# Four-layer graph neural network stack with normalisation over 128 graphs

A Trainium2 kernel in raw Bass, and a series of changes to it. Each change is traced through the code, then its result is given.

The kernel runs four graph layers over 128 graphs of 128 nodes and 64 features, four graphs to a group, with `x` held in SBUF. In layer 0, PE forms a product per graph and splits it over degree slots with one-hot matmuls into `bank[0]` and `bank[1]`. DVE adds the clipped slots into `acc`, Pool joins the halves into `hm`, PE transposes and multiplies the sum, and DVE adds the update to `x`. ACT evacuates most PSUM banks and prepares the next group's adjacency, ranks, degrees and padding while the current group runs. Each engine has its own unrolled or `Fori` stream, and counting semaphores such as `s_hi`, `s_T`, `s_hmT` and `s_np` order every shared buffer and PSUM bank.

## The inputs

The reference program's inputs, by name, type and shape:

~~~text
x: float32 [128, 128, 64]
adj: float32 [128, 128, 128]
nodemask: float32 [128, 128]
L0_gnn_W1: float32 [128, 192]
L0_gnn_b1: float32 [192]
L0_gnn_W2: float32 [192, 64]
L0_gnn_b2: float32 [64]
L1_gnn_W0: float32 [64, 128]
L1_gnn_b0: float32 [128]
L1_gnn_W1: float32 [128, 128]
L1_gnn_b1: float32 [128]
L1_gnn_W2: float32 [128, 128]
L1_gnn_b2: float32 [128]
L1_gnn_Wout: float32 [128, 64]
L1_gnn_bout: float32 [64]
L2_gnn_weight: float32 [64, 64]
L2_gnn_bias: float32 [64]
L2_gnn_gamma: float32 [64]
L2_gnn_beta: float32 [64]
L3_gnn_t: float32 []
L3_gnn_W1: float32 [128, 64]
L3_gnn_b1: float32 [64]
L3_gnn_W2: float32 [64, 64]
L3_gnn_b2: float32 [64]
L3_gnn_E1: float32 [128, 64]
L3_gnn_be1: float32 [64]
L3_gnn_E2: float32 [64, 1]
L3_gnn_be2: float32 [1]
~~~

## The kernel

This version passes the check below. Parts that the changes do not touch are left out, as marked.

~~~python
import concourse.bass as bass
from concourse import mybir
from contextlib import ExitStack
F32 = mybir.dt.float32
F16 = mybir.dt.float16
I32 = mybir.dt.int32
ALU = mybir.AluOpType
ACT = mybir.ActivationFunctionType
AX = mybir.AxisListType
def gnn_stack_kernel(nc, a, out):
    B, N, F = a["x"].shape
    H = a["L0_gnn_W2"].shape[0]
    D1 = a["L1_gnn_W0"].shape[1]
    GS = 4
    NG = B // GS
    NI = NG // 2
    SC = 4
    EPS = 1e-5
    KEY = 257.0
    XC = 512
    NXC = B * F // XC
    GX = XC // F
    ctx = ExitStack()
    with ctx:
        def sb(name, shape, dt=F32):
            return ctx.enter_context(nc.sbuf_tensor(name, shape, dt))
        def sem(name):
            return ctx.enter_context(nc.semaphore(name))
# ... lines 29 to 83 left out
        h0 = sb("h0", [N, GS * F])
        hT0 = sb("hT0", [F + 1, 2, GS * N])
        ac32 = sb("ac32", [N, 2, 2 * H])
        ac_hi = sb("ac_hi", [N, 4, 2 * H], F16)
# ... lines 88 to 92 left out
        hn = sb("hn", [N, 2, (GS + 1) * F])
        hT = hT0
        msg = adj_in
        hid = sb("hid", [N, 2, GS * N])
# ... lines 97 to 101 left out
        bank = [ctx.enter_context(nc.psum_tensor(f"bank{n}", [N, 512], F32)) for n in range(8)]
# ... lines 103 to 143 left out
        ALL_W = 16 * len(loads)
        def load_adj(eng, g, p):
            eng.dma_start(adj_in[:, p, :].rearrange("i (b j) -> i b j", j=N), adj_v[:, ds(GS * g, GS), :])\
               .then_inc(s_adj[p], 16)
        def layernorm_std(act, n):
# ... lines 149 to 160 left out
            dve.wait_ge(s_lnstep, 2 * n)
            v.tensor_tensor(var[:, :], var[:, :], dif[:, :], ALU.add).then_inc(s_var64, 1)
            dve.wait_ge(s_std, n)
            v.reciprocal(rstd[:, :], std[:, :]).then_inc(s_rstd, 1)
            dve.wait_ge(s_rstd, n)
            v.scalar_tensor_tensor(out=nmr[:, :], in0=msum[:, :], scalar=-0.5, in1=rstd[:, :],
                                   op0=ALU.mult, op1=ALU.mult).then_inc(s_ln, 1)
        def stats(b):
            return nc.vector.bn_stats(bn6[:, ds(b, 1), :].rearrange("p a t -> p (a t)"), x[:, ds(b * F, F)])
        with nc.Block() as block:
            @block.sync
            def _(sp):
                load_adj(sp, 0, 0)
                for n in range(4):
                    sp.dma_start(x3[:, 32 * n:32 * n + 32, :], x_v[:, 32 * n:32 * n + 32, :]).then_inc(s_x[n], 16)
                load_adj(sp, 1, 1)
            @block.gpsimd
            def _(pool):
                g = nc.gpsimd
                g.memset(ident[:, :], 0.0)
                g.memset(ident16[:, :], 0.0)
                g.memset(rankw[:, :], 1.0).then_inc(s_pstep, 1)
                pool.wait_ge(s_pstep, 1)
                for m in (ident, ident16):
                    g.affine_select(out=m[:, :], in_=m[:, :], compare_op=ALU.not_equal, fill=1.0,
                                    base=0, pattern=[[-1, N]], channel_multiplier=1)
                g.affine_select(out=rankw[:, :], in_=rankw[:, :], compare_op=ALU.is_ge, fill=0.0,
                                base=0, pattern=[[1, N]], channel_multiplier=-1).then_inc(s_pstep, 1)
                pool.wait_ge(s_pstep, 2)
                g.affine_select(out=rankw[:, :], in_=rankw[:, :], compare_op=ALU.not_equal, fill=KEY,
                                base=0, pattern=[[-1, N]], channel_multiplier=1)
                g.memset(ones16[:, :], 1.0)
                g.memset(ones[:, :], 1.0)
                g.memset(eps_col[:, :], EPS)
                g.memset(hn[:, :, 0:F], 0.0)
                g.iota(key_i[:, :], pattern=[[SC, N // SC + 1]], base=int(KEY), channel_multiplier=0)\
                 .then_inc(s_const, 1)
                pool.wait_ge(s_wmax, 1)
                g.partition_all_reduce(wmax_all[:, :], wmax[:, :], N, bass.bass_isa.ReduceOp.max)\
                 .then_inc(s_wall, 1)
            @block.scalar
            def _(act):
                for dst, src in loads:
                    act.dma_start(dst, src).then_inc(s_w, 16)
                act.wait_ge(s_const, 1)
                layernorm_std(act, 1)
            @block.tensor
            def _(pe):
                pe.wait_ge(s_const, 1)
                pe.wait_ge(s_w, ALL_W)
                nc.tensor.transpose(bank[0][:, 0:N], nm_in[:, :], ident[:, :]).then_inc(s_nmT, 1)
                pe.wait_ge(s_nm, 1)
                nc.tensor.matmul(bank[1][:, 0:B], ones[:, :], nm[:, :], start=True, stop=True).then_inc(s_cnt, 1)
            @block.vector
            def _(dve):
                v = nc.vector
                steps = [0]
                def settled(ins):
                    steps[0] += 1
                    ins.then_inc(s_vstep, 1)
                    dve.wait_ge(s_vstep, steps[0])
                v.memset(wmax[:, :], 0.0)
                v.memset(hT0[F:F + 1, :, :], 1.0)
                v.memset(wac[F:F + 1, H:2 * H], 0.0)
                dve.wait_ge(s_w, ALL_W)
                settled(v.tensor_tensor(wac[0:F, 0:H], w1a[:, :], w1b[:, :], ALU.add))
                v.tensor_copy(wac[0:F, H:2 * H], w1b[:, :])
                settled(v.tensor_scalar(wac[:, 0:H], wac[:, 0:H], -1.0, None, ALU.mult))
                v.tensor_reduce(wmax[0:F + 1, :], wac[:, :], AX.X, ALU.max, apply_absolute_value=True)\
                 .then_inc(s_wmax, 1)
                dve.wait_ge(s_nmT, 1)
                v.tensor_copy(nm[:, :], bank[0][:, 0:B]).then_inc(s_nm, 1)
                dve.wait_ge(s_cnt, 1)
                settled(v.tensor_reduce(cnt_col[:, :], bank[1][:, 0:B], AX.X, ALU.add))
                v.reciprocal(rcnt[:, :], cnt_col[:, :])
                dve.wait_ge(s_wall, 1)
                settled(v.tensor_scalar(wmax_all[:, :], wmax_all[:, :], 2.0 ** -60, None, ALU.max))
                settled(v.tensor_scalar(wexp[:, :].bitcast(I32), wmax_all[:, :].bitcast(I32), 0x7F800000, None,
                                        ALU.bitwise_and))
                v.tensor_scalar(unscale[:, :], wexp[:, :], -(2.0 ** -8), None, ALU.mult)
                settled(v.reciprocal(wscale[:, :], wexp[:, :]))
                settled(v.tensor_scalar(wscale[:, :], wscale[:, :], 2.0 ** 8, None, ALU.mult))
                settled(v.tensor_scalar(wac[:, :], wac[:, :], wscale[0:F + 1, :], None, ALU.mult))
                dve.wait_ge(s_const, 1)
                v.tensor_copy(slot_key[:, :], key_i[:, :])
                for n in range(4):
                    dve.wait_ge(s_x[n], 16)
                    with dve.Fori(0, 4) as j:
                        for e in range(8):
                            last = stats(32 * n + 8 * j + e)
                        last.then_inc(s_bn, 1)
                dve.wait_ge(s_bn, 16)
                layernorm_scales(dve, 1)
        s_adjTp = sem("adj_transposed")
        s_sg = sem("sign_made")
        s_mask = sem("mask_made")
        s_rank = sem("ranks_made")
        s_rs = sem("ranks_copied")
        s_deg = sem("degree_row_copied")
        s_nop = sem("slot_count_step")
        s_n = sem("slot_counts_ready")
        s_np = sem("padding_counted")
        s_npad = sem("padding_copied")
        s_h = sem("h_normalised")
        s_hTp = sem("h_transposed")
        s_hT = sem("h_transpose_copied")
        s_AC = sem("AC_product_made")
        s_hi = sem("AC_high_part_made")
        s_lo = sem("AC_low_part_made")
        s_acc0 = sem("sum_initialised")
        s_G = sem("onehot_chunk_made")
        s_dA = sem("edges_in_bank0")
        s_dB = sem("edges_in_bank1")
        s_fA = sem("bank0_summed")
        s_fB = sem("bank1_summed")
        s_hm = sem("neighbour_sum_ready")
        s_T = sem("sum_transposed")
        s_hmT = sem("sum_transpose_copied")
        s_W2 = sem("layer0_update_made")
        s_x0 = sem("x_updated_layer0")
        s_bn0 = sem("layer1_stats_made")
        pT, pU = bank[6][:, 0:2 * N], bank[7][:, 0:F]
        pA3, pDeg, pH, pAC, pPad = bank[3], bank[4], bank[5], bank[2], bank[4]
        def known(v):
            return isinstance(v, int)
        def pe_adj(pe, g, p, use):
            pe.wait_ge(s_adj[p], use * 16 + 16)
            pe.wait_ge(s_rs, g)
            for q in range(GS):
                last = nc.tensor.transpose(pA3[:, q * N:(q + 1) * N], adj_in[:, p, q * N:(q + 1) * N], ident[:, :])
            last.then_inc(s_adjTp, 1)
        def pe_rank(pe, g, p):
            pe.wait_ge(s_mask, g + 1)
            pe.wait_ge(s_npad, g)
            pe.wait_ge(s_h, g + 1)
            pe.wait_ge(s_hT, g)
            nc.tensor.matmul(pA3[:, :], rankw[:, :], mask[:, p, :], start=True, stop=True)
            nc.tensor.matmul(pDeg[0:1, :], ones16[:, 0:1], mask[:, p, :], start=True, stop=True)
            nc.tensor.matmul(pDeg[F:F + 1, :], ones16[:, 0:1], mask[:, p, :], start=True, stop=True)\
              .then_inc(s_rank, 1)
            for q in range(GS):
                last = nc.tensor.transpose(pH[0:F, q * N:(q + 1) * N], h0[:, q * F:(q + 1) * F], ident[:, :])
            last.then_inc(s_hTp, 1)
        def pe_pad(pe, g, p):
            pe.wait_ge(s_n, g + 1)
            pe.wait_ge(s_deg, g + 1)
            nc.tensor.matmul(pPad[:, 0:GS], ones16[0:1, :], neg_slots[0:1, :], start=True, stop=False)
            for q in range(GS):
                last = nc.tensor.matmul(pPad[:, q:q + 1], mask[:, p, q * N:(q + 1) * N], ones16[:, 0:1],
                                        start=False, stop=(q == GS - 1))
            last.then_inc(s_np, 1)
        def pe_ac(pe, b, g, p, q):
            pe.wait_ge(s_hT, g + 1)
            pe.wait_ge(s_hi, b)
            nc.tensor.matmul(pAC[:, 0:2 * H], hT0[:, p, q * N:(q + 1) * N], wac[:, :], start=True, stop=True)\
              .then_inc(s_AC, 1)
        def pe_transpose_sum(pe, b, par):
            pe.wait_ge(s_hm, b + 1)
            pe.wait_ge(s_hmT, b)
            nc.tensor.transpose(pT[:, 0:N], hm[:, par, 0:N], ident[:, :])
            nc.tensor.transpose(pT[0:H - N, N:2 * N], hm[:, par, N:H], ident[:, :]).then_inc(s_T, 1)
        def pe_update(pe, b, g, p, q):
            pe.wait_ge(s_hmT, b + 1)
            pe.wait_ge(s_deg, g + 1)
            pe.wait_ge(s_x0, b)
            nc.tensor.matmul(pU, hmTa[:, q % 2, :], w2a[:, :], start=True, stop=False)
            nc.tensor.matmul(pU, hmTb[:, p, q * N:(q + 1) * N], w2b[:, :], start=False, stop=True).then_inc(s_W2, 1)
        def pe_slots(pe, b, g, q, cnt, prev):
            pe.wait_ge(s_lo, b + 1)
            pe.wait_ge(s_n, g + 1)
            n = pe.value_load(chunks[0:1, ds(b, 1)], min_val=2, max_val=N // SC)
            with pe.Fori(0, n) as c:
                pe.reg_mov(prev, cnt)
                pe.reg_add(cnt, cnt, 1)
                for half, (ps, free, done) in enumerate(((bank[0], s_fA, s_dA), (bank[1], s_fB, s_dB))):
                    pe.wait_ge(free, prev)
                    for k, part in enumerate((ac_hi, ac_lo)):
                        nc.tensor.matmul(ps[:, 0:2 * H].rearrange("p (t h) -> p t h", t=2), ident16[:, :],
                                         part[:, q, 0:H].unsqueeze(1).broadcast_to([N, 2, H]),
                                         start=(k == 0), stop=False)
                    if half == 0:
                        pe.wait_ge(s_G, cnt)
                    for t in range(2):
                        hot = onehot[:, ds(c * (SC * N) + (2 * half + t) * N, N)]
                        for k, part in enumerate((ac_hi, ac_lo)):
                            last = nc.tensor.matmul(ps[:, t * H:(t + 1) * H], hot, part[:, q, H:2 * H],
                                                    start=False, stop=(k == 1 and t == 1))
                    last.then_inc(done, 1)
        def around(i, body, *more):
            for u in range(2):
                g = 2 * i + u
                for q in range(GS):
                    nxt = None if known(g) and g == NG - 1 else g + 1
                    body(8 * i + 4 * u + q, g, u, q, nxt, 1 - u, i if u == 0 else i + 1)
        def all_iterations(eng, body):
            around(0, body)
            with eng.Fori(1, NI - 1) as i:
                around(i, body)
            around(NI - 1, body)
        def group_of(b, g, u, q, back):
            r = q - back
            if 0 <= r < GS:
                return g, u, r
            return (g - 1, 1 - u, r + GS) if r < 0 else (g + 1, 1 - u, r - GS)
        def act_adj(act, g, p):
            act.wait_ge(s_adjTp, g + 1)
            nc.scalar.activation(adjT[:, ds(g * (GS * N), GS * N)], pA3[:, :], ACT.Copy)
            nc.scalar.activation(sgn[:, :], pA3[:, :], ACT.Sign).then_inc(s_sg, 1)
            act.wait_ge(s_sg, g + 1)
            nc.scalar.activation(mask[:, p, :], sgn[:, :], ACT.Relu).then_inc(s_mask, 1)
            act.wait_ge(s_hTp, g)
            for q in range(GS):
                last = nc.scalar.activation(h0[:, q * F:(q + 1) * F], x[:, ds((g * GS + q) * F, F)], ACT.Relu,
                                            bias=nmr[:, ds(g * GS + q, 1)], scale=rstd[:, ds(g * GS + q, 1)])
            last.then_inc(s_h, 1)
        def act_rank(act, g, p):
            act.wait_ge(s_rank, g + 1)
            for t in range(SC):
                last = nc.scalar.activation(rs[:, p, :, t, :], pA3[:, :].rearrange("p (q j) -> p q j", q=GS),
                                            ACT.Copy, bias=-float(t))
            last.then_inc(s_rs, 1)
            act.wait_ge(s_hTp, g + 1)
            nc.scalar.activation(hT0[0:F, p, :], pH[0:F, :], ACT.Copy).then_inc(s_hT, 1)
        def act_pad(act, g, p):
            act.wait_ge(s_np, g + 1)
            nc.scalar.activation(neg_pad[:, p, :], pPad[:, 0:GS], ACT.Copy, scale=0.5).then_inc(s_npad, 1)
        def act_degrees(act, g, p, updates):
            act.wait_ge(s_rank, g + 1)
            if updates is not None:
                act.wait_ge(s_W2, updates)
            nc.scalar.activation(hmTb[F:F + 1, p, :], pDeg[F:F + 1, :], ACT.Copy).then_inc(s_deg, 1)
        def act_ac(act, b, q):
            act.wait_ge(s_AC, b + 1)
            if not (known(b) and b < 2):
                act.wait_ge(s_lo, b - 1)
                act.wait_ge(s_acc0, b - 1)
            nc.scalar.activation(ac32[:, q % 2, :], pAC[:, 0:2 * H], ACT.Copy)
            nc.scalar.activation(ac_hi[:, q, :], pAC[:, 0:2 * H], ACT.Copy).then_inc(s_hi, 1)
        def act_init(act, b, g, p, q):
            act.wait_ge(s_npad, g + 1)
            act.wait_ge(s_hi, b + 1)
            if not (known(b) and b < 4):
                act.wait_ge(s_hm, b - 3)
            nc.scalar.activation(acc[:, q, :].rearrange("p (t h) -> p t h", t=2),
                                 ac32[:, q % 2, 0:H].unsqueeze(1).broadcast_to([N, 2, H]), ACT.Relu,
                                 scale=neg_pad[:, p, q:q + 1]).then_inc(s_acc0, 1)
        def act_sum(act, b, p, q):
            act.wait_ge(s_T, b + 1)
            nc.scalar.activation(hmTa[:, q % 2, :], pT[:, 0:N], ACT.Copy, scale=unscale[:, 0:1])
            nc.scalar.activation(hmTb[0:H - N, p, q * N:(q + 1) * N], pT[0:H - N, N:2 * N], ACT.Copy,
                                 scale=unscale[0:H - N, 0:1]).then_inc(s_hmT, 1)
        def dve_counts(dve, g):
            dve.wait_ge(s_rank, g + 1)
            nc.vector.tensor_reduce(maxdeg[:, :], pDeg[0:1, :].rearrange("p (q j) -> p q j", q=GS), AX.X, ALU.max)\
              .then_inc(s_nop, 1)
            dve.wait_ge(s_nop, 3 * g + 1)
            nc.vector.tensor_scalar(maxdeg_i[:, :], maxdeg[:, :], float(SC + 1), float(SC - 1), ALU.max, ALU.add)\
              .then_inc(s_nop, 1)
            dve.wait_ge(s_nop, 3 * g + 2)
            nc.vector.tensor_scalar(chunks[:, ds(g * GS, GS)], maxdeg_i[:, :], 2, None, ALU.arith_shift_right)\
              .then_inc(s_nop, 1)
            dve.wait_ge(s_nop, 3 * g + 3)
            if not (known(g) and g == 0):
                dve.wait_ge(s_np, g)
            nc.vector.tensor_scalar(neg_slots[:, :], chunks[:, ds(g * GS, GS)], -float(SC), None, ALU.mult)\
              .then_inc(s_n, 1)
        def dve_onehot(p, q, c):
            nc.vector.tensor_scalar(onehot[:, ds(c * (SC * N), SC * N)],
                                    rs[:, p, q, :, :].rearrange("p t j -> p (t j)"),
                                    slot_key[:, ds(c, 1)], None, ALU.is_equal).then_inc(s_G, 1)
        def dve_slots(dve, b, g, u, q, cnt, prev):
            dve.wait_ge(s_acc0, b + 1)
            dve.wait_ge(s_n, g + 1)
            n = dve.value_load(chunks[0:1, ds(b, 1)], min_val=2, max_val=N // SC)
            def chunk():
                a2 = acc[:, q, :]
                dve.wait_ge(s_dA, cnt)
                dve.wait_ge(s_fB, prev)
                nc.vector.scalar_tensor_tensor(out=a2, in0=bank[0][:, 0:2 * H], scalar=0.0, in1=a2,
                                               op0=ALU.min, op1=ALU.add).then_inc(s_fA, 1)
                dve.wait_ge(s_dB, cnt)
                dve.wait_ge(s_fA, cnt)
                nc.vector.scalar_tensor_tensor(out=a2, in0=bank[1][:, 0:2 * H], scalar=0.0, in1=a2,
                                               op0=ALU.min, op1=ALU.add).then_inc(s_fB, 1)
            with dve.Fori(0, n - 1) as c:
                dve.reg_mov(prev, cnt)
                dve.reg_add(cnt, cnt, 1)
                dve_onehot(u, q, c + 1)
                chunk()
            dve.reg_mov(prev, cnt)
            dve.reg_add(cnt, cnt, 1)
            if not (known(b) and b == B - 1):
                g1, p1, q1 = group_of(b, g, u, q, -1)
                dve.wait_ge(s_rs, g1 + 1)
                dve_onehot(p1, q1, 0)
            chunk()
        def dve_update(dve, b):
            xb = x[:, ds(b * F, F)]
            dve.wait_ge(s_x0, b)
            dve.wait_ge(s_W2, b + 1)
            nc.vector.tensor_tensor(xb, pU, xb, ALU.add).then_inc(s_x0, 1)
            if not (known(b) and b == 0):
                stats(b - 1)
        def pool_low(pool, b, q):
            pool.wait_ge(s_hi, b + 1)
            nc.gpsimd.tensor_tensor(ac_lo[:, q, :], ac32[:, q % 2, :], ac_hi[:, q, :], ALU.subtract)\
              .then_inc(s_lo, 1)
        def pool_sum(pool, b, g, q, total):
            pool.wait_ge(s_n, g + 1)
            n = pool.value_load(chunks[0:1, ds(b, 1)], min_val=2, max_val=N // SC)
            pool.reg_add(total, total, n)
            pool.wait_ge(s_fB, total)
            nc.gpsimd.tensor_tensor(hm[:, q % 2, :], acc[:, q, 0:H], acc[:, q, H:2 * H], ALU.add).then_inc(s_hm, 1)
        with nc.Block() as block:
            @block.sync
            def _(sp):
                with sp.Fori(1, NI) as i:
                    for p in range(2):
                        sp.wait_ge(s_adjTp, 2 * i + p - 1)
                        load_adj(sp, 2 * i + p, p)
            @block.tensor
            def _(pe):
                cnt, prev = pe.alloc_register("pe_chunk"), pe.alloc_register("pe_chunk_before")
                pe.reg_mov(cnt, 0)
                pe_adj(pe, 0, 0, 0)
                pe_rank(pe, 0, 0)
                pe_pad(pe, 0, 0)
                pe_ac(pe, 0, 0, 0, 0)
                pe_ac(pe, 1, 0, 0, 1)
                def step(b, g, u, q, nxt, p, use):
                    if nxt is not None:
                        if q == 0:
                            pe_adj(pe, nxt, p, use)
                        if q == 1:
                            pe_rank(pe, nxt, p)
                        if q == 3:
                            pe_pad(pe, nxt, p)
                    if not (known(b) and b + 2 >= B):
                        pe_ac(pe, b + 2, *group_of(b, g, u, q, -2))
                    if not (known(b) and b < 2):
                        pe_transpose_sum(pe, b - 2, q % 2)
                    if not (known(b) and b < 3):
                        pe_update(pe, b - 3, *group_of(b, g, u, q, 3))
                    pe_slots(pe, b, g, q, cnt, prev)
                all_iterations(pe, step)
                pe_transpose_sum(pe, B - 2, 0)
                pe_update(pe, B - 3, NG - 1, 1, 1)
                pe_transpose_sum(pe, B - 1, 1)
                pe_update(pe, B - 2, NG - 1, 1, 2)
                pe_update(pe, B - 1, NG - 1, 1, 3)
            @block.scalar
            def _(act):
                act_adj(act, 0, 0)
                act_rank(act, 0, 0)
                act_degrees(act, 0, 0, None)
                act_pad(act, 0, 0)
                act_ac(act, 0, 0)
                act_ac(act, 1, 1)
                act_init(act, 0, 0, 0, 0)
                def step(b, g, u, q, nxt, p, use):
                    if nxt is not None:
                        if q == 0:
                            act_adj(act, nxt, p)
                        if q == 1:
                            act_rank(act, nxt, p)
                        if q == 3:
                            act_degrees(act, nxt, p, None if known(nxt) and nxt < 2 else GS * nxt - GS)
                    if not (known(b) and b + 2 >= B):
                        act_ac(act, b + 2, (q + 2) % GS)
                    if not (known(b) and b < 2):
                        act_sum(act, b - 2, *group_of(b, g, u, q, 2)[1:])
                    if nxt is not None and q == 3:
                        act_pad(act, nxt, p)
                    if not (known(b) and b + 1 >= B):
                        act_init(act, b + 1, *group_of(b, g, u, q, -1))
                all_iterations(act, step)
                act_sum(act, B - 2, 1, 2)
                act_sum(act, B - 1, 1, 3)
            @block.vector
            def _(dve):
                cnt, prev = dve.alloc_register("dve_chunk"), dve.alloc_register("dve_chunk_before")
                dve.reg_mov(cnt, 0)
                dve_counts(dve, 0)
                dve.wait_ge(s_rs, 1)
                dve_onehot(0, 0, 0)
                def step(b, g, u, q, nxt, p, use):
                    if nxt is not None and q == 2:
                        dve_counts(dve, nxt)
                    dve_slots(dve, b, g, u, q, cnt, prev)
                    if not (known(b) and b < 3):
                        dve_update(dve, b - 3)
                all_iterations(dve, step)
                for b in range(B - 3, B):
                    dve_update(dve, b)
                dve.wait_ge(s_x0, B)
                stats(B - 1).then_inc(s_bn0, 1)
            @block.gpsimd
            def _(pool):
                total = pool.alloc_register("pool_chunks")
                pool.reg_mov(total, 0)
                pool_low(pool, 0, 0)
                pool_low(pool, 1, 1)
                def step(b, g, u, q, nxt, p, use):
                    if not (known(b) and b + 2 >= B):
                        pool_low(pool, b + 2, (q + 2) % GS)
                    pool_sum(pool, b, g, q, total)
                all_iterations(pool, step)
        s_hn1 = [sem(f"l1_h_normalised{u}") for u in range(2)]
        s_p1 = [sem(f"l1_stage_done{u}") for u in range(2)]
        s_c1 = [sem(f"l1_stage_copied{u}") for u in range(2)]
        s_t1 = [sem(f"l1_update_step{u}") for u in range(2)]
        s_bn1 = sem("layer2_stats_made")
        ST = 8
        def norm_graph(s_done, u, b, q, last):
            ins = nc.scalar.activation(hn[:, u, (q + 1) * F:(q + 2) * F], x[:, ds((b + q) * F, F)], ACT.Relu,
                                       bias=nmr[:, ds(b + q, 1)], scale=rstd[:, ds(b + q, 1)])
            if last:
                ins.then_inc(s_done, 1)
        def grp(u, i):
            return 2 * i + u
        with nc.Block() as block:
            @block.tensor
            def _(pe):
                turn = [pe.alloc_register(f"l1_turn{u}") for u in range(2)]
                for u in range(2):
                    pe.reg_mov(turn[u], 1)
                with pe.Fori(0, NI) as i:
                    for st in range(ST):
                        for u in range(2):
                            ps = bank[4 * u + (st % 2)]
                            b0 = GS * grp(u, i)
                            pe.wait_ge(s_c1[u], ST * i + st)
                            if st == 0:
                                pe.wait_ge(s_hn1[u], turn[u])
                                pe.reg_add(turn[u], turn[u], 1)
                            for q in range(GS):
                                cols = slice(q * N, (q + 1) * N)
                                if st == 0:
                                    last = nc.tensor.transpose(ps[0:F, cols], hn[:, u, (q + 1) * F:(q + 2) * F], ident[:, :])
                                elif st == 1:
                                    last = nc.tensor.matmul(ps[:, cols], hT[:, u, cols], l1w0[:, :], start=True, stop=True)
                                elif st in (2, 4, 6):
                                    last = nc.tensor.matmul(ps[:, cols], msg[:, u, cols],
                                                            adjT[:, ds((b0 + q) * N, N)], start=True, stop=True)
                                elif st in (3, 5):
                                    w = l1w1 if st == 3 else l1w2
                                    last = nc.tensor.matmul(ps[:, cols], hid[:, u, cols], w[:, :], start=True, stop=True)
                                else:
                                    last = nc.tensor.matmul(ps[:, q * F:(q + 1) * F], hid[:, u, cols], l1wo[:, :],
                                                            start=True, stop=True)
                            last.then_inc(s_p1[u], 1)
            @block.scalar
            def _(act):
                layernorm_std(act, 2)
                act.wait_ge(s_ln, 2)
                for u in range(2):
                    for q in range(GS):
                        norm_graph(s_hn1[u], u, GS * u, q, q == GS - 1)
                def group_pair(i, more):
                    for st in range(ST):
                        for u in range(2):
                            if st in (0, 2, 4, 6):
                                act.wait_ge(s_p1[u], ST * i + st + 1)
                            ps = bank[4 * u + (st % 2)]
                            if st == 0:
                                nc.scalar.activation(hT[0:F, u, :], ps[0:F, :], ACT.Copy).then_inc(s_c1[u], 1)
                            elif st in (2, 4, 6):
                                nc.scalar.activation(hid[:, u, :], ps[:, :], ACT.Relu).then_inc(s_c1[u], 1)
                            elif more:
                                q = st // 2
                                norm_graph(s_hn1[u], u, GS * grp(u, i + 1), q, q == GS - 1)
                with act.Fori(0, NI - 1) as i:
                    group_pair(i, True)
                group_pair(NI - 1, False)
            @block.vector
            def _(dve):
                dve.wait_ge(s_bn0, 1)
                layernorm_scales(dve, 2)
                def group_pair(i):
                    for st in (1, 3, 5):
                        for u in range(2):
                            ps = bank[4 * u + (st % 2)]
                            dve.wait_ge(s_p1[u], ST * i + st + 1)
                            if st == 1:
                                nc.vector.tensor_copy(msg[:, u, :], ps[:, :]).then_inc(s_c1[u], 1)
                            else:
                                bias = l1b1 if st == 3 else l1b2
                                nc.vector.tensor_tensor(
                                    msg[:, u, :].rearrange("p (q d) -> p q d", q=GS),
                                    ps[:, :].rearrange("p (q d) -> p q d", q=GS),
                                    bias[:, :].unsqueeze(1).broadcast_to([N, GS, D1]), ALU.add).then_inc(s_c1[u], 1)
                    for u in range(2):
                        ps = bank[4 * u + 1]
                        b0 = GS * grp(u, i)
                        up3 = upd[:, u, :].rearrange("p (q f) -> p q f", q=GS)
# ... lines 656 to 679 left out
        with nc.Block() as block:
            @block.tensor
            def _(pe):
                with pe.Fori(0, NI) as i:
                    for st in range(2):
                        for u in range(2):
                            ps = bank[4 * u + st]
                            b0 = GS * grp(u, i)
                            pe.wait_ge(s_c2[u], 2 * i + st)
                            if st == 0:
                                pe.wait_ge(s_hn2[u], i + 1)
                            for q in range(GS):
                                cols = slice(q * N, (q + 1) * N)
                                if st == 0:
                                    hq = hn[:, u, (q + 1) * F:(q + 2) * F]
                                    nc.tensor.matmul(ps[0:F, cols], hq, adjT[:, ds((b0 + q) * N, N)],
                                                     start=True, stop=False)
                                    last = nc.tensor.matmul(ps[0:F, cols], hq, ident[:, :], start=False, stop=True)
                                else:
                                    last = nc.tensor.matmul(ps[:, q * F:(q + 1) * F], hT[:, u, cols], l2w[:, :],
                                                            start=True, stop=True)
                            last.then_inc(s_p2[u], 1)
            @block.scalar
            def _(act):
                layernorm_std(act, 3)
                act.wait_ge(s_ln, 3)
                for u in range(2):
                    for q in range(GS):
                        norm_graph(s_hn2[u], u, GS * u, q, q == GS - 1)
                def group_pair(i, more):
                    if more:
                        for u in range(2):
                            act.wait_ge(s_p2[u], 2 * i + 1)
                            for q in range(GS):
                                norm_graph(s_hn2[u], u, GS * grp(u, i + 1), q, q == GS - 1)
                    for u in range(2):
                        b0 = GS * grp(u, i)
                        act.wait_ge(s_p2[u], 2 * i + 2)
                        nc.scalar.activation(y[:, ds(b0 * F, GS * F)], bank[4 * u + 1][:, 0:GS * F], ACT.Copy)
                        act.wait_ge(s_n2[u], i)
                        nc.scalar.activation(upd[:, u, :], bank[4 * u + 1][:, 0:GS * F], ACT.Square)\
                          .then_inc(s_c2[u], 1)
                with act.Fori(0, NI - 1) as i:
                    group_pair(i, True)
                group_pair(NI - 1, False)
            @block.vector
            def _(dve):
                dve.wait_ge(s_bn1, NI)
                layernorm_scales(dve, 3)
                with dve.Fori(0, NI) as i:
                    for u in range(2):
                        dve.wait_ge(s_p2[u], 2 * i + 1)
                        nc.vector.tensor_copy(hT[0:F, u, :], bank[4 * u][0:F, :]).then_inc(s_c2[u], 1)
                    for u in range(2):
                        dve.wait_ge(s_c2[u], 2 * i + 2)
                        nc.vector.tensor_reduce(ss[:, ds(GS * grp(u, i), GS)],
                                                upd[:, u, :].rearrange("p (q f) -> p q f", q=GS), AX.X, ALU.add)\
                          .then_inc(s_n2[u], 1)
# ... lines 738 to 753 left out
        def yc(c):
            return y[:, ds(c * XC, XC)]
# ... lines 756 to 761 left out
        with nc.Block() as block:
            @block.tensor
            def _(pe):
                def add(ps, k, src, ready, done, first, last):
                    pe.wait_ge(ready, k + 1)
                    nc.tensor.matmul(ps[:, :], ones[:, :], src, start=first, stop=last).then_inc(done, 1)
                for ps, off, ready, done in ((bank[0], 0, s_ym, s_yms), (bank[1], 2, s_dm, s_dms)):
                    add(ps, 0, tmp[:, off, :], ready, done, True, False)
                    for k in range(1, NXC):
                        add(ps, k, tmp[:, off + k % 2, :], ready, done, False, k == NXC - 1)
            @block.vector
            def _(dve):
# ... lines 774 to 785 left out
                settled(v.tensor_reduce(stat[:, 0, :], bank[0][:, :].rearrange("p (g f) -> p f g", f=F), AX.X, ALU.add))
                v.tensor_scalar(stat[:, 1, :], stat[:, 0, :], rcnt[:, :], None, ALU.mult).then_inc(s_mean, 1)
                dve.wait_ge(s_mean, 1)
                with dve.Fori(0, NXC) as c:
# ... lines 790 to 810 left out
            def _(act):
                act.activation(ss[:, :], ss[:, :], ACT.Sqrt).then_inc(s_nrm, 1)
                for c in range(NXC):
                    act.wait_ge(s_d, c + 1)
                    if c >= 2:
                        act.wait_ge(s_dms, c - 1)
                    act.activation(tmp[:, 2 + c % 2, :], yc(c), ACT.Square).then_inc(s_dq, 1)
                act.wait_ge(s_vb, 5)
                act.activation(stat[:, 4, :], stat[:, 3, :], ACT.Sqrt, bias=eps_col[:, 0:1]).then_inc(s_var, 1)
                layernorm_std(act, 4)
            @block.gpsimd
            def _(pool):
                g = nc.gpsimd
                for c in range(NXC):
                    pool.wait_ge(s_y, c + 1)
                    if c >= 2:
                        pool.wait_ge(s_yms, c - 1)
                    g.tensor_tensor(g3(tmp[:, c % 2, :]), g3(yc(c)), per_graph(nm, c), ALU.mult).then_inc(s_ym, 1)
                for c in range(NXC):
                    pool.wait_ge(s_dq, c + 1)
                    t = g3(tmp[:, 2 + c % 2, :])
                    g.tensor_tensor(t, t, per_graph(nm, c), ALU.mult).then_inc(s_dm, 1)
                with pool.Fori(0, NXC) as c:
                    pool.wait_ge(s_ya, c + 1)
                    g.tensor_tensor(g3(yc(c)), g3(yc(c)), per_feature(beta[:, :]), ALU.add).then_inc(s_yb, 1)
                    pool.wait_ge(s_yb, c + 1)
                    g.tensor_tensor(g3(yc(c)), g3(yc(c)), per_graph(nm, c), ALU.mult).then_inc(s_yc, 1)
# ... lines 838 to 841 left out
        with nc.Block() as block:
            @block.tensor
            def _(pe):
                with pe.Fori(0, NI) as i:
                    for st in range(3):
                        for u in range(2):
                            ps = bank[4 * u + st]
                            b0 = GS * grp(u, i)
                            pe.wait_ge(s_c3[u], 3 * i + st)
                            if st == 0:
                                pe.wait_ge(s_hn3[u], i + 1)
                                for q in range(GS):
                                    cols = slice(q * N, (q + 1) * N)
                                    hq = hn[:, u, (q + 1) * F:(q + 2) * F]
                                    nc.tensor.matmul(ps[:, cols], hn[:, u, q * F:(q + 2) * F],
                                                     adjT[:, ds((b0 + q) * N, N)], start=True, stop=True)
                                    last = nc.tensor.transpose(ps[0:F, cols], hq, ident[:, :])
                            elif st == 1:
                                last = nc.tensor.matmul(ps[0:F, :], l3w1[:, :], msg[:, u, :], start=True, stop=True)
                            else:
                                for q in range(GS):
                                    cols = slice(q * N, (q + 1) * N)
                                    last = nc.tensor.matmul(ps[:, q * F:(q + 1) * F], hT[:, u, cols], l3w2[:, :],
                                                            start=True, stop=True)
                            last.then_inc(s_p3[u], 1)
            @block.scalar
            def _(act):
                nc.scalar.activation(std[:, 0:1], eps_col[:, 0:1], ACT.Tanh)
                act.wait_ge(s_ln, 4)
                for u in range(2):
                    for q in range(GS):
                        norm_graph(s_hn3[u], u, GS * u, q, q == GS - 1)
                def group_pair(i, more):
                    for u in range(2):
                        act.wait_ge(s_p3[u], 3 * i + 2)
                        nc.scalar.activation(hT[0:F, u, :], bank[4 * u + 1][0:F, :], ACT.Tanh, bias=l3b1[:, 0:1])\
                          .then_inc(s_c3[u], 1)
                        if more:
                            for q in range(GS):
                                norm_graph(s_hn3[u], u, GS * grp(u, i + 1), q, q == GS - 1)
                with act.Fori(0, NI - 1) as i:
                    group_pair(i, True)
                group_pair(NI - 1, False)
            @block.vector
            def _(dve):
                with dve.Fori(0, NI) as i:
                    for u in range(2):
                        dve.wait_ge(s_p3[u], 3 * i + 1)
                        nc.vector.tensor_copy(msg[:, u, :], bank[4 * u][:, :]).then_inc(s_c3[u], 1)
                    for u in range(2):
                        dve.wait_ge(s_p3[u], 3 * i + 3)
                        dve.wait_ge(s_out[u], 16 * i)
                        nc.vector.tensor_tensor(upd[:, u, :], bank[4 * u + 2][:, 0:GS * F],
                                                x[:, ds(GS * grp(u, i) * F, GS * F)], ALU.add).then_inc(s_c3[u], 1)
            @block.sync
            def _(sp):
                with sp.Fori(0, NI) as i:
                    for u in range(2):
                        sp.wait_ge(s_c3[u], 3 * i + 3)
                        sp.dma_start(out_v[:, ds(GS * grp(u, i), GS), :],
                                     upd[:, u, :].rearrange("p (q f) -> p q f", q=GS)).then_inc(s_out[u], 16)
                for u in range(2):
                    sp.wait_ge(s_out[u], 16 * NI)
_INS = ["x", "adj", "nodemask", "L0_gnn_W1", "L0_gnn_b1", "L0_gnn_W2", "L0_gnn_b2",
# ... lines 906 to 908 left out
_OUTS = [((128, 128, 64), "float32")]
def kernel(**inputs):
# ... lines 911 to 916 left out
    for name in _INS:
        v = _np.ascontiguousarray(inputs[name])
        arrays[f"in_{name}_dram"] = v
        args[name] = nc.dram_tensor(f"in_{name}_dram", v.shape, _mybir.dt.from_np(v.dtype), kind="ExternalInput").ap()
    outs = [nc.dram_tensor(f"out_{i}_dram", s, _mybir.dt.from_np(_np.dtype(d)), kind="ExternalOutput").ap()
# ... lines 922 to 926 left out
~~~

## The check

Each version is built for the chip and then run in the instruction-level simulator with its race detector on. The run must end, and the outputs must be finite and agree with the reference within bounds. A version can fail by a data race (a PSUM bank conflict among them), a semaphore race, a deadlock, NaN or inf, wrong values, a read of memory that it has not written, or a refusal by the build. The simulator fills memory that was never written with NaN and refuses most reads of bytes that still belong to an earlier tile.

## Change 1, to the kernel above

~~~diff
--- before.py
+++ after.py
@@ -279,8 +279,8 @@
         s_W2 = sem("layer0_update_made")
         s_x0 = sem("x_updated_layer0")
         s_bn0 = sem("layer1_stats_made")
-        pT, pU = bank[6][:, 0:2 * N], bank[7][:, 0:F]
-        pA3, pDeg, pH, pAC, pPad = bank[3], bank[4], bank[5], bank[2], bank[4]
+        pT, pU = bank[6][:, 0:2 * N], bank[6][:, 2 * N:2 * N + F]
+        pA3, pDeg, pH, pAC, pPad = bank[3], bank[4], bank[5], bank[2], bank[7]
         def known(v):
             return isinstance(v, int)
         def pe_adj(pe, g, p, use):
@@ -291,7 +291,8 @@
             last.then_inc(s_adjTp, 1)
         def pe_rank(pe, g, p):
             pe.wait_ge(s_mask, g + 1)
-            pe.wait_ge(s_npad, g)
+            pe.wait_ge(s_deg, g)
+            pe.wait_ge(s_n, g)
             pe.wait_ge(s_h, g + 1)
             pe.wait_ge(s_hT, g)
             nc.tensor.matmul(pA3[:, :], rankw[:, :], mask[:, p, :], start=True, stop=True)
@@ -303,7 +304,7 @@
             last.then_inc(s_hTp, 1)
         def pe_pad(pe, g, p):
             pe.wait_ge(s_n, g + 1)
-            pe.wait_ge(s_deg, g + 1)
+            pe.wait_ge(s_npad, g)
             nc.tensor.matmul(pPad[:, 0:GS], ones16[0:1, :], neg_slots[0:1, :], start=True, stop=False)
             for q in range(GS):
                 last = nc.tensor.matmul(pPad[:, q:q + 1], mask[:, p, q * N:(q + 1) * N], ones16[:, 0:1],
@@ -381,11 +382,9 @@
             last.then_inc(s_rs, 1)
             act.wait_ge(s_hTp, g + 1)
             nc.scalar.activation(hT0[0:F, p, :], pH[0:F, :], ACT.Copy).then_inc(s_hT, 1)
-        def act_pad(act, g, p):
+        def act_pad(act, g, p, updates):
             act.wait_ge(s_np, g + 1)
             nc.scalar.activation(neg_pad[:, p, :], pPad[:, 0:GS], ACT.Copy, scale=0.5).then_inc(s_npad, 1)
-        def act_degrees(act, g, p, updates):
-            act.wait_ge(s_rank, g + 1)
             if updates is not None:
                 act.wait_ge(s_W2, updates)
             nc.scalar.activation(hmTb[F:F + 1, p, :], pDeg[F:F + 1, :], ACT.Copy).then_inc(s_deg, 1)
@@ -512,8 +511,7 @@
             def _(act):
                 act_adj(act, 0, 0)
                 act_rank(act, 0, 0)
-                act_degrees(act, 0, 0, None)
-                act_pad(act, 0, 0)
+                act_pad(act, 0, 0, None)
                 act_ac(act, 0, 0)
                 act_ac(act, 1, 1)
                 act_init(act, 0, 0, 0, 0)
@@ -523,14 +521,12 @@
                             act_adj(act, nxt, p)
                         if q == 1:
                             act_rank(act, nxt, p)
-                        if q == 3:
-                            act_degrees(act, nxt, p, None if known(nxt) and nxt < 2 else GS * nxt - GS)
                     if not (known(b) and b + 2 >= B):
                         act_ac(act, b + 2, (q + 2) % GS)
                     if not (known(b) and b < 2):
                         act_sum(act, b - 2, *group_of(b, g, u, q, 2)[1:])
                     if nxt is not None and q == 3:
-                        act_pad(act, nxt, p)
+                        act_pad(act, nxt, p, None if known(nxt) and nxt < 2 else GS * nxt - GS)
                     if not (known(b) and b + 1 >= B):
                         act_init(act, b + 1, *group_of(b, g, u, q, -1))
                 all_iterations(act, step)
~~~

The change moves `pU` into `bank[6]` beside `pT` and `pPad` into `bank[7]`, merges `act_degrees` into `act_pad`, and replaces waits in `pe_rank` and `pe_pad`. Two things are to be checked: whether PE, ACT and DVE accesses to `pT` and `pU` in `bank[6]` are kept apart, and whether `pe_rank` rewrites `pDeg` only after `act_pad` and `dve_counts` have read it.

In PE's `step`, `pe_transpose_sum` for graph b - 2 comes before `pe_update` for graph b - 3. At b = 3 the transposes of sum 1 write `pT` and raise `s_T` to 2; the matmuls of update 0 then write `pU`, columns `2 * N:2 * N + F` of the same `bank[6]`. `act_sum` for graph 1 waits only for `s_T` at 2 and reads `pT[:, 0:N]`. `pe_update` for graph 0 waits for `s_hmT` at 1, `s_deg` at 1 and `s_x0` at 0, none of which follows that read. The Trainium skill's PSUM page says that disjoint columns of one bank and quadrant still collide, and nothing orders this pair. `dve_update` reading `pU` against the transposes of step 4 is a second such pair, one step later.

`pe_rank` for g awaits `s_deg` at g, raised by the copy of `pDeg[F:F + 1, :]` in `act_pad`, and `s_n` at g, raised after the `tensor_reduce` of `pDeg[0:1, :]`. Both reads precede the rewrite. The race is ACT's read of `bank[6]` against PE's write.

Verdict: it fails with a data race.

Result: the version failed with a data race.

~~~text
PsumBankConflict: PSUM bank conflict (core 0): Activation READ(bank6) and the earlier PE WRITE(bank6) both use PSUM bank 6, partitions 0-31, and nothing orders them: the earlier instruction is PE instruction #298 and engine Activation is only synchronized with PE instructions through #296. Two engines may not access one 2048-byte PSUM bank within the same 32-partition quadrant at the same time, reads included and whether or not their bytes overlap (here partitions 0-127 on PE and 0-127 on Activation): the bank is one single-ported RAM per partition and the hardware does not arbitrate. On trn2 the NEFF runs to completion and NRT reports TRAINIUM_NC_ERROR_TYPE_PSUM_COLLISION (NRT_EXEC_COMPLETED_WITH_ERR, code 1004), a colliding read can return corrupted data and a colliding Activation or DVE write is mostly dropped; measured for every pairing of a PE write, an Activation read or write and a DVE read or write in one block, clean across quadrants and across banks. Order the two with a semaphore wait, or put them on different banks. (neuron-cc's scheduler fences such pairs, in a pass concourse does not run; Tile serializes the accesses to each PSUM bank.)
[cut]
~~~

## Change 2, to the kernel above

~~~diff
--- before.py
+++ after.py
@@ -312,11 +312,16 @@
         def pe_ac(pe, b, g, p, q):
             pe.wait_ge(s_hT, g + 1)
             pe.wait_ge(s_hi, b)
+            if not (known(b) and b < 4):
+                pe.wait_ge(s_hmT, b - 3)
             nc.tensor.matmul(pAC[:, 0:2 * H], hT0[:, p, q * N:(q + 1) * N], wac[:, :], start=True, stop=True)\
               .then_inc(s_AC, 1)
         def pe_transpose_sum(pe, b, par):
             pe.wait_ge(s_hm, b + 1)
-            pe.wait_ge(s_hmT, b)
+            if not (known(b) and b + 4 > B):
+                pe.wait_ge(s_hi, b + 4)
+            else:
+                pe.wait_ge(s_hmT, b)
             nc.tensor.transpose(pT[:, 0:N], hm[:, par, 0:N], ident[:, :])
             nc.tensor.transpose(pT[0:H - N, N:2 * N], hm[:, par, N:H], ident[:, :]).then_inc(s_T, 1)
         def pe_update(pe, b, g, p, q):
~~~

The change adds a wait on `s_hmT` to `pe_ac` and, except for the last graphs, replaces the `s_hmT` wait in `pe_transpose_sum` by one on `s_hi`. Two things are to be checked: whether `act_sum` has read the previous `pT` before `pe_transpose_sum` overwrites it, and whether the `s_hmT` count awaited in `pe_ac` is reachable from what PE has issued by then.

`pe_transpose_sum` for b waits for `s_hi` at b + 4, raised by `act_ac` for b + 3. That call needs the product of `pe_ac` for b + 3, which now waits for `s_hmT` at b, raised by `act_sum` for b - 1. Through this chain the previous `pT` is read before it is overwritten; from b = B - 3 on, the direct `s_hmT` wait stays.

In PE's `step` at b = 2, `pe_ac` for graph 4 comes before `pe_transpose_sum` for graph 0. With b = 4 the new line waits for `s_hmT` at 1, and the count is 0. The first increment comes from `act_sum` for graph 0, which waits for `s_T` at 1, and that is raised by the transposes PE has not reached.

ACT closes the circle earlier still. Its step 2 starts with `act_ac` for graph 4, waiting for `s_AC` at 5. PE has issued products 0 to 3, so the count is 4, and the fifth is the matmul PE holds back. `act_sum` stands behind that wait, so neither queue can move.

Verdict: it deadlocks.

Result: the version deadlocked.

~~~text
DeadlockException: Deadlock detected!
simulate(): machine quiescent with 10 timeline(s) still parked — deadlock:
  Core 0: PE waits for ACT, ACT waits for PE.
  The program has branches, so an instruction said to be still to come may never run.
  Core 0: PE is stuck at I-904 (Matmult, kernel.py:317): sum_transpose_copied (Sem145) is 0 and must be >= 1. ACT I-2753 (Activation, kernel.py:415) would add 1, but comes 4 instructions after I-2748, where ACT is stuck; 23 more instructions would add to it.
  Core 0: ACT is stuck at I-2748 (EventSemaphore, just before kernel.py:402): AC_product_made (Sem134) is 4 and must be >= 5. PE I-904 (Matmult, kernel.py:317) would add 1, but PE is stuck at it; 19 more instructions would add to it.
[cut]
~~~

## Change 3, to the kernel above

~~~diff
--- before.py
+++ after.py
@@ -291,7 +291,8 @@
             last.then_inc(s_adjTp, 1)
         def pe_rank(pe, g, p):
             pe.wait_ge(s_mask, g + 1)
-            pe.wait_ge(s_npad, g)
+            pe.wait_ge(s_deg, g)
+            pe.wait_ge(s_n, g)
             pe.wait_ge(s_h, g + 1)
             pe.wait_ge(s_hT, g)
             nc.tensor.matmul(pA3[:, :], rankw[:, :], mask[:, p, :], start=True, stop=True)
~~~

The change makes `pe_rank` wait on `s_deg` and `s_n` for the previous group in place of `s_npad`. Two things are to be checked: whether `act_pad` has read the previous group's `pPad` before `pe_rank` writes `pDeg` in the same `bank[4]`, and whether `s_deg` and `s_n` reach `g` without depending on work PE issues after this wait.

`act_pad` for group g - 1 reads `pPad` and raises `s_npad` to g. In that same ACT step, or in the prologue for group 0, `act_init` for the first graph of group g - 1 waits for `s_npad` at g. Only after that wait does ACT issue `act_adj` for group g, whose last activation raises `s_h` to g + 1. `pe_rank` for g keeps `pe.wait_ge(s_h, g + 1)`, so the `pPad` read has completed before PE writes `pDeg` in `bank[4]`. The new waits cover the other two readers: `s_deg` at g follows the copy of `pDeg[F:F + 1, :]`, and `s_n` at g follows the `tensor_reduce` of `pDeg[0:1, :]` through the `s_nop` chain.

On PE, `pe_pad` for g - 1 is issued at q = 3 of the earlier group, or in the prologue, before `pe_rank` for g at q = 1. It waits for `s_n` at (g - 1) + 1 = g and `s_deg` at g. PE has therefore already passed both counts when it reaches the new waits; for g = 0 both ask for 0. They depend on nothing PE issues later.

Verdict: it passes the check.

Result: the version passed the check.
